# A change to a kernel

A Trainium2 kernel in raw Bass for eight cores. Each change is traced through the code before it is run; then its result is given, and at the end why.

## The inputs

From the reference program:

~~~python
kernel_name = 'mk_adaln_d1_jaxref_1024_7c2897'
def setup_inputs(seed: int = 0):
    np.random.seed(seed)
    _w = jnp.asarray
    def _L0_attn_setup():
        import jax, jax.numpy as jnp
        import numpy as np
        B, L, D = (4, 4096, 1024)
        NEG_BIG = -1e+30
        def log_g(x):
            return jnp.where(x >= 0.0, jnp.log(jax.nn.relu(x) + 0.5), -jax.nn.softplus(-x))
        key = jax.random.key(seed)
        ks = jax.random.split(key, 4)
        std = np.sqrt(2.0 / D)
        x = jax.random.normal(ks[0], (B, L, D), dtype=jnp.float32)
        W_f = jax.random.normal(ks[1], (D, D), dtype=jnp.float32) * std
        W_i = jax.random.normal(ks[2], (D, D), dtype=jnp.float32) * std
        W_h = jax.random.normal(ks[3], (D, D), dtype=jnp.float32) * std
        b_f = jnp.zeros((D,), dtype=jnp.float32)
        b_i = jnp.zeros((D,), dtype=jnp.float32)
        b_h = jnp.zeros((D,), dtype=jnp.float32)
        return {'x': x, 'W_f': W_f, 'b_f': b_f, 'W_i': W_i, 'b_i': b_i, 'W_h': W_h, 'b_h': b_h}
    _L0_attn_in = _L0_attn_setup()
    def _L0_ffn_setup():
        import jax, jax.numpy as jnp
        import numpy as np
        QB = 127.0
        EPS = 1e-05
        def _ste(x, q):
            return x + jax.lax.stop_gradient(q - x)
        def bitlinear(x, W, b):
            w_scale = jnp.clip(jnp.mean(jnp.abs(W)), EPS, None)
            Wq = _ste(W, jnp.clip(jnp.round(W / w_scale), -1.0, 1.0) * w_scale)
            x_scale = jnp.clip(jnp.max(jnp.abs(x), axis=-1, keepdims=True), EPS, None)
            xq = _ste(x, jnp.clip(jnp.round(x * (QB / x_scale)), -QB - 1.0, QB) * (x_scale / QB))
            return jnp.einsum('bnd,hd->bnh', xq, Wq) + b
        key = jax.random.key(seed)
        k0, k1, k2 = jax.random.split(key, 3)
        B, N, D = (8, 4096, 1024)
        H = int(D * 4.0)
        x = jax.random.normal(k0, (B, N, D), dtype=jnp.float32)
        W1 = jax.random.normal(k1, (H, D), dtype=jnp.float32) * 0.02
        b1 = jnp.zeros((H,), dtype=jnp.float32)
        W2 = jax.random.normal(k2, (D, H), dtype=jnp.float32) * 0.02
        b2 = jnp.zeros((D,), dtype=jnp.float32)
        return {'x': x, 'W1': W1, 'b1': b1, 'W2': W2, 'b2': b2}
    _L0_ffn_in = _L0_ffn_setup()
    _L0_c = _w((lambda *s: np.random.randn(*s).astype(np.float32) * 0.05)(8, 1024))
    _L0_wmod = _w((lambda *s: np.random.randn(*s).astype(np.float32) * 0.05)(1024, 6 * 1024) * (1024 ** -0.5))
    _d = {
        "L0_attn_x": _L0_attn_in["x"],
        "L0_attn_W_f": _L0_attn_in["W_f"],
        "L0_attn_b_f": _L0_attn_in["b_f"],
        "L0_attn_W_i": _L0_attn_in["W_i"],
        "L0_attn_b_i": _L0_attn_in["b_i"],
        "L0_attn_W_h": _L0_attn_in["W_h"],
        "L0_attn_b_h": _L0_attn_in["b_h"],
        "L0_ffn_W1": _L0_ffn_in["W1"],
        "L0_ffn_b1": _L0_ffn_in["b1"],
        "L0_ffn_W2": _L0_ffn_in["W2"],
        "L0_ffn_b2": _L0_ffn_in["b2"],
        "L0_c": _L0_c,
        "L0_wmod": _L0_wmod,
    }
    _x0 = _d["L0_attn_x"]
    _d["L0_attn_x"] = jax.random.normal(jax.random.fold_in(jax.random.key(seed), 1), (8, 2048, 1024), dtype=_x0.dtype)
    del _x0
    return _d
~~~

## The kernel

This version passes the check below. Parts that the changes do not touch are left out, as marked.

~~~python
import numpy as np
import concourse.bass as bass
import concourse.mybir as mybir
from concourse.bass_utils import run_bass_kernel_spmd
F32 = mybir.dt.float32
BF16 = mybir.dt.bfloat16
F16 = mybir.dt.float16
FP8 = mybir.dt.float8e4
U16 = mybir.dt.uint16
AF = mybir.ActivationFunctionType
ALU = mybir.AluOpType
AX = mybir.AxisListType
B, L, D, HID = 8, 2048, 1024, 4096
KC = D // 128
HC = HID // 128
NT = 512
T = L // NT
NP = HC // 2
RING = 12
PRE = 15
# ... lines 21 to 32 left out
def stream_jobs():
    jobs = [("mod", j) for j in range(PRE, 24)]
    n, m = 0, 24
    for half in range(2, 7):
        for c in ABS_PLAN[half]:
            if c == "m":
                jobs.append(("mod", m))
                m += 1
            else:
                jobs.append(("abs", 0, n))
# ... lines 43 to 58 stand in the diff
            s = n % 10
        elif n < t2:
            s = (n - t1) % 5
        else:
            s = (0, 1, 2, 3, 4, 10, 11)[(n - t2) % 7]
# ... lines 64 to 69 left out
def bank_users():
    users = [("st", 0, 0), ("st", 0, 1)]
    for q in range(4 * 2 * T):
        users += [("mix", q, gi) for gi in range(3)]
        t, e = q // 8, q % 8
        if e == (5 if t == 0 else 4) and t < 3:
# ... lines 76 to 89 stand in the diff
    nc = bass.Bass("TRN2", target_bir_lowering=False)
    def din(name, shape, dt=F32):
        return nc.dram_tensor(name, shape, dt, kind="ExternalInput").ap()
    xL = din("xL", [T, 128, KC * NT])
# ... lines 94 to 101 left out
    w2qd = nc.dram_tensor("w2qd", [KC, 128, HC * 128], FP8, kind="Internal").ap()
    def sb(name, shape, dt):
        return nc.alloc_sbuf_tensor(name, shape, dt).ap()
    X = sb("X", [128, T * KC * NT], BF16)
    HS = [sb("HS0", [128, KC * NT], BF16), sb("HS1", [128, KC * NT], BF16)]
    W1Q = sb("W1Q", [128, HC * 1024], FP8)
    RG = [sb("RG%d" % i, [128, 1024], F32) for i in range(5)]
    R = sb("R", [128, 44 * 1024], BF16)
# ... lines 110 to 114 left out
    MB = sb("MB", [128, NT], BF16)
    RB = sb("RB", [128, NT], BF16)
    MSQ = sb("MSQ", [128, NT], F32)
    B127 = sb("B127", [128, NT], BF16)
    BS1a = sb("BS1a", [128, NT], F32)
    SX = sb("SX", [128, 4 * NT], F32)
    LMX = sb("LMX", [128, 2 * NT], BF16)
# ... lines 122 to 126 left out
    GBW = sb("GBW", [128, KC], F32)
# ... lines 128 to 140 left out
    BS1 = [BS1a, SX[:, 0:NT]]
    BS2 = [SX[:, NT:2 * NT], SX[:, 2 * NT:3 * NT]]
    MC = MSQ[:, 0:256].bitcast(BF16)
    DGB = MSQ[:, 256:512].bitcast(BF16)
    SQ = W1Q[:, 24 * 1024:32 * 1024].bitcast(BF16)
    CBC = W1Q[:, 20 * 1024:24 * 1024].bitcast(F32)
    def kib(a, b):
        return R[:, a * 512:b * 512]
    def mw(e):
        return kib(6 * e, 6 * e + 6)
    G = [kib(48, 56).bitcast(F32), kib(56, 64).bitcast(F32)]
    S = [kib(64, 72).bitcast(F32), SX[:]]
    LT = [kib(72, 80).bitcast(F32), kib(80, 88).bitcast(F32)]
    PRM = [W1Q[:, i * 4096:(i + 1) * 4096].bitcast(F32) for i in range(5)]
    PRM += [kib(48 + 4 * i, 52 + 4 * i).bitcast(F32) for i in range(10)]
    H1 = [kib(0, 32), kib(32, 64)]
# ... lines 157 to 167 stand in the diff
    BFV, BIV, BHV = CPF[:, 0:8], CPF[:, 8:16], CPF[:, 16:24]
    B1V, B2V = CPF[:, 24:56], CPF[:, 56:64]
    for col, val in ((64, EPS_LN), (65, -0.5), (66, -MAGIC), (67, 0.0)):
        nc.const_aps.register(F32, val, CPF[:, col:col + 1])
    def sem(name):
        return nc.alloc_semaphore(name)
    sCN = sem("consts")
    sON = sem("ones")
# ... lines 176 to 183 stand in the diff
    sSil = sem("silu_c")
    sCb = sem("c_copied")
    sMod = sem("mod_done")
# ... lines 187 to 190 left out
    sMn = sem("ln_mean")
    sVr = sem("ln_var")
    sRs = sem("ln_rstd")
# ... lines 194 to 198 left out
    sTh = sem("gate_sigmoid")
    sX2 = sem("x2")
    sAbA = sem("abs_act")
    sAbD = sem("abs_dve")
    sAsum = sem("abs_sum")
    sAmm = sem("abs_mm")
    sWsc = sem("w_scale")
    sTm = sem("tern_round")
    sTq = sem("tern_sign")
# ... lines 208 to 210 left out
    sDg = sem("scale_diag")
    sBc = sem("scale_bc")
    sBv = sem("scale_evac")
    sXq = sem("x_quant")
    sF1 = sem("ffn1_mm")
    sE1 = sem("ffn1_scale")
    sGe = sem("gelu")
    sHq = sem("h_quant")
    sF2 = sem("ffn2_mm")
    sO1 = sem("out_scale")
    sO2 = sem("out_add")
    def xt(t, k=None, n=1):
        o = t * KC * NT
        if k is None:
            return X[:, o:o + KC * NT]
        return X[:, o + k * NT:o + (k + n) * NT]
    def ch(buf, k, n=1):
        return buf[:, k * NT:(k + n) * NT]
    def wide(ap, n):
        return ap.rearrange("p (n c) -> p n c", n=n)
    def rep(ap, n):
        return ap.unsqueeze(1).to_broadcast([128, n, NT])
    def slot(s):
        return MODC[:, s * 8:(s + 1) * 8]
    def ring_slot(n):
        return RG[SLOT[n]]
    def ring_wait(E, n):
        E.wait_ge(sRing[SLOT[n]], 16 * SLOT_N[n])
    def item_abs(m, i):
        return job_index("abs", m, i)
    def item_tern(m, i):
        return job_index("tern", m, i)
    def wait_ring_free(E, n):
# ... lines 244 to 250 stand in the diff
        job = JOBS[p]
        if job[0] == "mod":
            E.wait_ge(sMod, job[1] + 1)
        elif job[0] == "tern":
            E.wait_ge(sTq, 32 * job[1] + job[2] + 1)
# ... lines 256 to 264 left out
    def bank(*user):
        return PS[bank_pos(*user) % 8]
    def wait_bank_free(E, *user):
# ... lines 268 to 273 left out
        elif u[0] == "st" and u[2] == 0:
            E.wait_ge(sMn, u[1] + 1)
        elif u[0] == "st":
            E.wait_ge(sVr, u[1] + 1)
        elif u[0] == "abs":
# ... lines 279 to 284 stand in the diff
            return wmodC[job[1]]
        return (w1T if job[1] == 0 else w2T)[job[2]]
    def sync_program(E):
        def load_item(n):
# ... lines 289 to 327 stand in the diff
        E.dma_start(out=wide(xt(0), KC), in_=wide(xL[0], KC)).then_inc(sX[0], 16)
        E.memset(ONB[:], 1.0)
        E.memset(ONF[:], 1.0).then_inc(sON, 1)
        E.wait_ge(sPr[5], 16)
        E.dma_start(out=mw(0), in_=wmx[0]).then_inc(sMW[0], 16)
        E.wait_ge(sPr[10], 16)
        E.dma_start(out=mw(1), in_=wmx[1]).then_inc(sMW[1], 16)
# ... lines 335 to 337 left out
        E.dma_start(out=wide(xt(1), KC), in_=wide(xL[1], KC)).then_inc(sX[1], 16)
        for e in range(4, KC):
            E.dma_start(out=mw(e), in_=wmx[e]).then_inc(sMW[e], 16)
        ring_wait(E, job_index("mod", 20))
        E.dma_start(out=wide(xt(2), KC), in_=wide(xL[2], KC)).then_inc(sX[2], 16)
        E.wait_ge(sMix, 3 * 10)
        E.dma_start(out=wide(xt(3), KC), in_=wide(xL[3], KC)).then_inc(sX[3], 16)
        def tern_round(m, i):
            n = item_tern(m, i)
            ring_wait(E, n)
            E.wait_ge(sWsc, m + 1)
            E.tensor_scalar(ring_slot(n), ring_slot(n), WSI[:, m:m + 1], MAGIC,
# ... lines 350 to 356 stand in the diff
            for i in range(4):
                tern_round(1, 4 * d + i)
            if d >= 1:
                store_w2q(d - 1)
        store_w2q(KC - 1)
    def tensor_program(E):
        def stats(n, src):
            slot_sq = SQ if n < 5 else HS[(n % 4) % 2]
            b0, b1 = (bank("st", n, 0), bank("st", n, 1)) if n < 5 else (PS[6], PS[7])
            if n < 5:
                wait_bank_free(E, "st", n, 0)
            for k in range(KC):
                E.matmul(b0[:, :], ONB[:], ch(src, k), start=(k == 0), stop=(k == KC - 1))
            if n < 5:
                wait_bank_free(E, "st", n, 1)
            E.wait_ge(sSq, 2 * n + 2)
            for k in range(KC):
                i = E.matmul(b1[:, :], ONB[:], ch(slot_sq, k), start=(k == 0),
                             stop=(k == KC - 1))
            i.then_inc(sSt, 1)
        def abs_sum(m):
            b = bank("abs") if m == 0 else PS[6]
            if m == 0:
                wait_bank_free(E, "abs")
            E.wait_ge(sAsum, m + 1)
            E.matmul(b[:, 0:1], ONF[:], ASUM[:, m:m + 1], start=True,
                     stop=True).then_inc(sAmm, 1)
        def max_transposes(c):
            t = bank("tp") if c == 0 else PS[6]
            if c == 0:
                wait_bank_free(E, "tp")
            E.wait_ge(sMc, c + 1)
            for b in range(4):
                i = E.matmul(t[:, b * 128:(b + 1) * 128], MC[:, b * 128:(b + 1) * 128],
                             IDB[:], start=True, stop=True)
            i.then_inc(sTp, 1)
        def scale_bcast(c):
            b0, b1 = (bank("bc", 0), bank("bc", 1)) if c == 0 else (PS[6], PS[7])
            if c == 0:
                wait_bank_free(E, "bc", 0)
                wait_bank_free(E, "bc", 1)
            E.wait_ge(sDg, c + 1)
            E.matmul(b0[:, :], ONB[:], DGB[:], start=True, stop=True)
            E.matmul(b1[:, :], ONF[:], DGF[c][:], start=True, stop=True).then_inc(sBc, 1)
        def mix_group(q):
# ... lines 402 to 404 left out
            for gi in range(3):
                wait_bank_free(E, "mix", q, gi)
                b = bank("mix", q, gi)
                for k in range(KC):
                    if e == 0 and gi == 0:
                        E.wait_ge(sHh, 8 * t + k + 1)
                    i = E.matmul(b[:, :],
                                 mw(e)[:, gi * 1024 + k * 128:gi * 1024 + (k + 1) * 128],
                                 ch(HS[t % 2], k), start=(k == 0), stop=(k == KC - 1))
                i.then_inc(sMix, 1)
        def ffn1_pair(t, p):
            g = NP * t + p
            bank = 2 * (g % 3)
            if g >= 3:
                E.wait_ge(sE1, g - 2)
# ... lines 420 to 427 stand in the diff
                E.wait_ge(sXq, 2 * (t + 1))
            for c in range(2):
                hc = 2 * p + c
                for k in range(KC):
                    i = E.matmul(PS[bank + c][:, :],
# ... lines 433 to 452 stand in the diff
        E.wait_ge(sX[0], 16)
        stats(0, xt(0))
        for q in range(8 * T):
            t, e = q // 8, q % 8
            mix_group(q)
            if e == (5 if t == 0 else 4) and t < 3:
                stats(t + 1, xt(t + 1))
# ... lines 460 to 469 stand in the diff
            if p == 1:
                E.wait_ge(sBv, 1)
                E.wait_ge(sX2, 16)
                stats(5, xt(1))
            if p == 9:
                E.wait_ge(sMn, 6)
                E.wait_ge(sVr, 6)
                max_transposes(1)
            if p == 12:
                scale_bcast(1)
        for p in range(NP):
            ffn1_pair(1, p)
            if p == 3:
                E.wait_ge(sBv, 2)
# ... lines 484 to 520 stand in the diff
        E.dma_start(out=IDF[:], in_=idn).then_inc(sCN, 16)
        E.wait_ge(sCN, 48)
        E.activation(CBC, CBC, AF.Silu).then_inc(sSil, 1)
        def squares(n, half, src):
            slot_sq = SQ if n < 5 else HS[(n % 4) % 2]
            if 1 <= n < 5:
                E.wait_ge(sSt, n)
            E.activation(ch(slot_sq, 4 * half, 4), src, AF.Square).then_inc(sSq, 1)
        def mean(n):
            E.wait_ge(sSt, n + 1)
            if n >= 1:
                E.wait_ge(sNa, n)
            b = bank("st", n, 0) if n < 5 else PS[6]
            E.activation(MB[:], b[:, :], AF.Identity, scale=1.0 / D)
            E.activation(MSQ[:], b[:, :], AF.Square, scale=1.0 / D).then_inc(sMn, 1)
        def rstd(n):
            E.wait_ge(sVr, n + 1)
            E.activation(MSQ[:], MSQ[:], AF.Ln, bias=EPS_LN).then_inc(sA, ca.up())
            E.wait_ge(sA, ca.n)
            E.activation(RB[:], MSQ[:], AF.Exp, scale=-0.5).then_inc(sRs, 1)
        def evac(q):
            h, e, i = q // 4, q % 8, q % 4
            if i == 0 and h >= 2:
                E.wait_ge(sX2, 4 * (h - 1))
            E.wait_ge(sMix, 3 * q + 1)
            E.activation(ch(S[h % 2], i), bank("mix", q, 0)[:, :], AF.Softplus, scale=-1.0,
                         bias=NBF[:, e:e + 1]).then_inc(sEvA, 1)
            E.wait_ge(sMix, 3 * q + 2)
            E.activation(ch(LT[h % 2], i), bank("mix", q, 1)[:, :], AF.Softplus, scale=-1.0,
                         bias=NBI[:, e:e + 1]).then_inc(sEvA, 1)
            E.wait_ge(sMix, 3 * q + 3)
            E.activation(ch(G[h % 2], i), bank("mix", q, 2)[:, :], AF.Identity,
                         bias=BHP[:, e:e + 1]).then_inc(sEvA, 1)
        def gate_sig(h):
            E.wait_ge(sD, h + 1)
            E.activation(S[h % 2], S[h % 2], AF.Sigmoid, scale=-1.0)
            E.activation(LT[h % 2], G[h % 2], AF.Sigmoid, bias=-0.5).then_inc(sTh, 1)
# ... lines 558 to 562 left out
        def tern_sign(m, i):
            n = item_tern(m, i)
            E.wait_ge(sTm, 32 * m + i + 1)
            if m == 0:
                if i == 20:
                    E.wait_ge(sCb, 1)
# ... lines 569 to 580 stand in the diff
            E.wait_ge(sBc, c + 1)
            b0, b1 = (bank("bc", 0), bank("bc", 1)) if c == 0 else (PS[6], PS[7])
            E.activation(b127, b0[:, :], AF.Identity)
            E.activation(bs[:], b1[:, :], AF.Identity).then_inc(sBv, 1)
        def gelu_pair(t, p):
            g = NP * t + p
# ... lines 587 to 593 stand in the diff
                E.activation(ch(H1[t % 2], hc), ch(ET[g % 2], c), AF.Gelu,
                             bias=B1V[:, hc:hc + 1]).then_inc(sGe, 1)
        E.wait_ge(sX[0], 16)
        squares(0, 0, xt(0, 0, 4))
        squares(0, 1, xt(0, 4, 4))
        mean(0)
        rstd(0)
        n_abs = 0
        n_tern = 0
        for h in range(2 * T):
            t, s = h // 2, h % 2
            for i in range(4):
                evac(4 * h + i)
                if t == 0 and s == 1 and i < 2:
                    if i == 0:
                        E.wait_ge(sX[1], 16)
                    squares(1, i, xt(1, 4 * i, 4))
                if t in (1, 2) and s == 0 and i in (0, 2):
                    if i == 0:
                        E.wait_ge(sX[t + 1], 16)
                    squares(t + 1, i // 2, xt(t + 1, 2 * i, 4))
                if h == 5 and i in (0, 2):
                    if i == 0:
                        E.wait_ge(sX2, 8)
# ... lines 618 to 627 stand in the diff
                    if h == 6:
                        rstd(4)
                    if h >= 1:
                        gate_sig(h - 1)
                    if 2 <= h < 7:
                        for r in range(ABS_PLAN[h].count("a")):
                            while ABS_KIND[n_abs] != "a":
# ... lines 635 to 646 stand in the diff
        E.wait_ge(sX2, 16)
        squares(5, 0, xt(1, 0, 4))
        squares(5, 1, xt(1, 4, 4))
        for p in range(NP):
            gelu_pair(0, p)
            if p < 10:
                tern_sign(0, 12 + 2 * p)
                tern_sign(0, 13 + 2 * p)
# ... lines 655 to 657 left out
            if p == 1:
                mean(5)
            if p == 2:
                rstd(5)
            if p == 11:
                scale_evac(1, BS1[1], B127X)
        for p in range(NP):
            gelu_pair(1, p)
            if p < 10:
                abs_item(1, 12 + 2 * p)
# ... lines 668 to 701 stand in the diff
        def small(i):
            i.then_inc(sV, q_.up())
        def settle():
# ... lines 705 to 710 left out
        def mod_col(j):
            if j < PRE:
                E.wait_ge(sPr[j], 16)
                w = PRM[j]
            else:
                ring_wait(E, job_index("mod", j))
                w = ring_slot(job_index("mod", j))
            c = CBG if j >= 40 else CBC
            E.scalar_tensor_tensor(w[:], w[:], 1.0, c, ALU.mult, ALU.mult,
                                   accum_out=MODC[:, j:j + 1]).then_inc(sMod, 1)
        def var(n):
            E.wait_ge(sMn, n + 1)
            b = bank("st", n, 1) if n < 5 else PS[7]
            E.scalar_tensor_tensor(MSQ[:], b[:, :], 1.0 / D, MSQ[:], ALU.mult,
                                   ALU.subtract).then_inc(sVr, 1)
        def norm_sub(n, half, src):
            buf = HS[(n % 4) % 2]
            E.wait_ge(sRs, n + 1)
            small(E.tensor_tensor(wide(ch(buf, 4 * half, 4), 4), wide(src, 4), rep(MB, 4),
                                  ALU.subtract))
        def norm_mul(n, half, last):
            buf = HS[(n % 4) % 2]
            settle()
            i = E.tensor_tensor(wide(ch(buf, 4 * half, 4), 4), wide(ch(buf, 4 * half, 4), 4),
# ... lines 735 to 739 left out
        def affine(n, k, mul, add, done):
            c = ch(HS[(n % 4) % 2], k)
            E.tensor_scalar(c, c, mul[:, k:k + 1], add[:, k:k + 1], ALU.mult,
                            ALU.add).then_inc(done, 1)
        def sign_floor(dst, src, extra):
            small(E.tensor_scalar(dst[:], src, 0.0, 2.0, ALU.is_ge, ALU.mult))
            small(E.tensor_scalar(TMPa[:], src, -1.0, None, ALU.mult))
            settle()
            small(E.tensor_scalar(dst[:], dst[:], -1.0, extra, ALU.add, ALU.mult))
# ... lines 749 to 761 left out
        def gate_scan(h):
# ... lines 763 to 768 left out
            if t < 3:
                settle()
                small(E.tensor_copy(KL[:, e:e + 4], wide(G[h % 2], 4)[:, :, NT - 1]))
        def gate_x2(h):
# ... lines 773 to 776 left out
            for i in range(4):
                x = xt(t, e + i)
                E.scalar_tensor_tensor(x, ch(G[h % 2], i), GAN[:, e + i:e + i + 1], x, ALU.mult,
                                       ALU.add).then_inc(sX2, 1)
# ... lines 781 to 785 left out
        def abs_total(m):
            if m == 0:
                wait_abs(E, m, ABS_KIND.rindex("d"))
                wait_abs(E, m, ABS_KIND.rindex("a"))
            else:
                wait_abs(E, m, 31)
            E.tensor_reduce(ASUM[:, m:m + 1], ABS[m][:], AX.X, ALU.add).then_inc(sAsum, 1)
        def w_scale(m):
            E.wait_ge(sAmm, m + 1)
            b = bank("abs") if m == 0 else PS[6]
            small(E.tensor_scalar(WSV[:, m:m + 1], b[:, 0:1], 1.0 / (HID * D), EPS_Q,
                                  ALU.mult, ALU.max))
            settle()
            E.reciprocal(WSI[:, m:m + 1], WSV[:, m:m + 1]).then_inc(sWsc, 1)
        mc_ = Count()
        def combine(c, mx):
            settle()
            if c >= 1:
                E.wait_ge(sTp, c)
                E.wait_ge(sBc, c)
            E.tensor_tensor(MC, mx[:, 0:NT], mx[:, NT:2 * NT], ALU.max).then_inc(sMc, mc_.up())
        def scales(c, m):
# ... lines 808 to 810 left out
            b = bank("tp") if c == 0 else PS[6]
# ... lines 812 to 826 left out
            E.tensor_tensor(wide(DGF[c], 4), IDF[:].unsqueeze(1).to_broadcast([128, 4, 128]),
# ... lines 828 to 835 left out
        def h2_norm(n, half):
            t = n - 4
            norm_sub(n, half, xt(t, 4 * half, 4))
            norm_mul(n, half, half == 1)
            if half == 0:
                settle()
            else:
                E.wait_ge(sNa, n + 1)
            for k in range(4 * half, 4 * half + 4):
                affine(n, k, CB1, slot(3), sH2)
        def magnitude(dst, src):
            small(E.tensor_scalar(dst.bitcast(U16), src.bitcast(U16), 0x7FFF, None,
                                  ALU.bitwise_and))
        def h2_max(n):
            buf = HS[(n % 4) % 2]
            tmp = SQ[:, 0:2 * NT] if n == 4 else AB
            E.wait_ge(sH2, 8 * (n - 3))
            E.wait_ge(sMc, mc_.n)
            settle()
            magnitude(LMX[:], ch(buf, 0, 2))
            for k in (2, 4, 6):
                settle()
                magnitude(tmp, ch(buf, k, 2))
                settle()
                small(E.tensor_tensor(LMX[:], LMX[:], tmp, ALU.max))
        def x_quant(t, c):
            E.wait_ge(sBv, c + 1)
            quant(HS[t % 2], 0, B127X, sXq)
            quant(HS[t % 2], 4, B127X, sXq)
        def ffn1_evac(t, p):
            g = NP * t + p
# ... lines 867 to 872 stand in the diff
            E.wait_ge(sGe, 2 * (NP * t + p + 1))
            settle()
            if p == 0:
                E.wait_ge(sMc, mc_.n)
            magnitude(MX if p == 0 else AB, ch(H1[t % 2], 2 * p, 2))
        def h_max(t, p):
            if p >= 1:
                settle()
                small(E.tensor_tensor(MX, MX, AB, ALU.max))
        def ffn1_step(t, p):
            if p >= 2:
                h_mag(t, p - 2)
            ffn1_evac(t, p)
            if p >= 2:
                h_max(t, p - 2)
        def ffn1_rest(t):
            for p in (NP - 2, NP - 1):
                h_mag(t, p)
                h_max(t, p)
        def h_quant(t, c, k):
# ... lines 893 to 905 stand in the diff
                                   ALU.add).then_inc(sO2, 1)
        def plan(h, lo, hi):
            d = sum(ABS_PLAN[k].count("a") + ABS_PLAN[k].count("d") for k in range(2, h))
            m = 24 + sum(ABS_PLAN[k].count("m") for k in range(2, h))
            for n, c in enumerate(ABS_PLAN[h]):
                if c == "m":
                    if lo <= n < hi:
                        mod_col(m)
# ... lines 914 to 918 left out
        def ln1_norm(n):
            for half in range(2):
                norm_sub(n, half, xt(n, 4 * half, 4))
                norm_mul(n, half, half == 1)
                if half == 0:
                    settle()
                else:
                    E.wait_ge(sNa, n + 1)
                for k in range(4 * half, 4 * half + 4):
                    affine(n, k, CA1, slot(0), sHh)
        E.wait_ge(sSil, 1)
        for j in range(6):
            mod_col(j)
        var(0)
        for j in range(6, 9):
            mod_col(j)
        for half in range(2):
            norm_sub(0, half, xt(0, 4 * half, 4))
            norm_mul(0, half, half == 1)
        for j in range(9, 16):
            mod_col(j)
# ... lines 940 to 944 left out
            affine(0, k, CA1, slot(0), sHh)
        for h in range(1, 2 * T):
# ... lines 947 to 956 stand in the diff
                sign_floor(GAN, slot(2), -1.0)
                E.tensor_tensor(GAN[:], GAN[:], TMPa[:], ALU.mult).then_inc(sGa, 1)
                gate_x2(0)
            elif h < 6:
                if s == 1:
                    var(t + 1)
                    plan(h, 0, 1)
                    ln1_norm(t + 1)
# ... lines 965 to 978 left out
            elif h == 6:
                var(4)
                plan(6, 0, 2)
                h2_norm(4, 0)
                h2_norm(4, 1)
                gate_v(5)
# ... lines 985 to 1000 stand in the diff
            ffn1_step(0, p)
            if p == 2:
                var(5)
            if p == 3:
                h2_norm(5, 0)
            if p == 4:
                h2_norm(5, 1)
            if p == 5:
                h2_max(5)
                combine(1, LMX)
# ... lines 1011 to 1016 left out
            if p == 9:
                scales(1, 0)
            if p == 10:
                gate_x2(7)
            if p == 12:
                x_quant(1, 1)
        ffn1_rest(0)
        combine(2, MX)
        for p in range(NP):
            ffn1_step(1, p)
            if p == 3:
# ... lines 1028 to 1040 stand in the diff
        small(E.tensor_tensor(GB[:], GB[:], TMPa[:], ALU.mult))
        settle()
# ... lines 1043 to 1084 stand in the diff
        block.scalar(scalar_program)
        block.tensor(tensor_program)
        block.gpsimd(gpsimd_program)
    return nc
_NC_CACHE = None
def kernel(L0_attn_x, L0_attn_W_f, L0_attn_b_f, L0_attn_W_i, L0_attn_b_i,
# ... lines 1091 to 1121 left out
    def cols(v, n):
        return v.reshape(n, 128).T
    constv = np.broadcast_to(np.array([EPS_LN, 1.0, -MAGIC, 0.0], np.float32), (128, 4))
    in_maps = []
    for b in range(B):
        m = dict(shared)
        m["xL"] = np.ascontiguousarray(
            x[b].T.reshape(KC, 128, T, NT).transpose(2, 1, 0, 3).reshape(T, 128, KC * NT))
# ... lines 1130 to 1138 left out
    for b in range(B):
        oi = np.asarray(res.results[b]["out_img"], dtype=np.float32)
        outs.append(np.ascontiguousarray(oi.reshape(D, L).T))
    return np.stack(outs, axis=0)
~~~

## The check

Each version is built for the chip and then run in the instruction-level simulator with its race detector on. The run must end, and the outputs must be finite and agree with the reference within bounds. A version can fail by a data race, a semaphore race, a deadlock, NaN or inf, wrong values, a read of memory that it has not written, or a refusal by the build. The simulator fills memory that was never written with NaN and refuses most reads of bytes that still belong to an earlier tile.

## Change 1, to the kernel above

~~~diff
--- before.py
+++ after.py
@@ -43,16 +43,15 @@
                 n += 1
     jobs += [("tern", 0, i) for i in range(32)]
     jobs += [("abs", 1, i) for i in range(32)]
-    jobs += [("tern", 1, i) for i in range(4)]
-    for i in range(8):
-        jobs += [("mod", 40 + i), ("tern", 1, 4 + i)]
-    jobs += [("tern", 1, i) for i in range(12, 32)]
+    jobs += [("tern", 1, i) for i in range(8)]
+    jobs += [("mod", 40 + i) for i in range(8)]
+    jobs += [("tern", 1, i) for i in range(8, 32)]
     return jobs
 JOBS = stream_jobs()
 def job_index(kind, *args):
     return JOBS.index((kind,) + args)
 def slot_table():
-    t1, t2 = job_index("tern", 0, 0), job_index("tern", 1, 0)
+    t1, t2 = job_index("tern", 0, 0), job_index("mod", 40)
     slots, count, prev, last = [], [], [], {}
     for n in range(len(JOBS)):
         if n < t1:
@@ -76,14 +75,16 @@
             users += [("st", t + 1, 0), ("st", t + 1, 1)]
         if q == 8 * 2 + 7:
             users += [("st", 4, 0), ("st", 4, 1)]
-        if q == 8 * 3 + 3:
+        if q == 8 * 3 + 6:
             users += [("abs",)]
-        if q == 8 * 3 + 6:
-            users += [("tp",)]
         if q == 8 * 3 + 7:
-            users += [("bc", 0), ("bc", 1)]
+            users += [("tp",), ("bc", 0), ("bc", 1)]
     return users
 USERS = bank_users()
+def ffn2_order():
+    return [(2 * ph + t, 4 * half + d) for ph in range(2) for half in range(2)
+            for t in range(2) for d in range(4)]
+F2ORDER = ffn2_order()
 def bank_pos(*user):
     return USERS.index(user)
 def build_nc():
@@ -157,11 +158,12 @@
     ET = [kib(64, 68).bitcast(F32), kib(68, 72).bitcast(F32)]
     MX, AB = kib(72, 74), kib(74, 76)
     OT = [kib(76, 78).bitcast(F32), kib(78, 80).bitcast(F32)]
-    W2S = [kib(80, 84).bitcast(FP8), kib(84, 88).bitcast(FP8)]
+    W2S = [kib(80, 84).bitcast(FP8), kib(84, 88).bitcast(FP8),
+           kib(64, 68).bitcast(FP8), kib(68, 72).bitcast(FP8)]
     CBG = kib(76, 80).bitcast(F32)
     B127X = LMX[:, 0:NT]
     RG += [W1Q[:, i * 4096:(i + 1) * 4096].bitcast(F32) for i in range(5)]
-    RG += ET
+    RG += [HS[1][:, 0:2048].bitcast(F32), HS[1][:, 2048:4096].bitcast(F32)]
     DGF = [kib(72, 74).bitcast(F32)] + [SX[:, 3 * NT:4 * NT]] * 7
     PSALL = nc.alloc_psum_tensor("PS", [128, 8 * NT], F32).ap()
     PS = [PSALL[:, i * NT:(i + 1) * NT] for i in range(8)]
@@ -176,8 +178,8 @@
     sX = [sem("x_tile%d" % t) for t in range(T)]
     sMW = [sem("mw%d" % e) for e in range(KC)]
     sRing = [sem("ring%d" % i) for i in range(RING)]
-    sWs = [sem("w2q_store%d" % i) for i in range(2)]
-    sWl = [sem("w2q_load%d" % i) for i in range(2)]
+    sWs = [sem("w2q_store%d" % i) for i in range(4)]
+    sWl = [sem("w2q_load%d" % i) for i in range(4)]
     sOD = [sem("out_dma%d" % i) for i in range(2)]
     sV = sem("dve_chain")
     sA = sem("act_chain")
@@ -244,7 +246,7 @@
         p = SLOT_PREV[n]
         if p is None:
             if SLOT[n] >= 10:
-                E.wait_ge(sGe, 64)
+                E.wait_ge(sF1, 2 * NP)
             elif SLOT[n] >= 5:
                 E.wait_ge(sMod, PRE)
             return
@@ -279,6 +281,8 @@
             E.wait_ge(sWsc, 1)
         elif u[0] == "tp":
             E.wait_ge(sDg, 1)
+    def ffn2_bank(n):
+        return PS[(n + 4) % 6 if n < 16 else (n - 14) % 6]
     def job_source(n):
         job = JOBS[n]
         if job[0] == "mod":
@@ -289,39 +293,38 @@
             wait_ring_free(E, n)
             E.dma_start(out=ring_slot(n), in_=job_source(n)).then_inc(sRing[SLOT[n]], 16)
         def store_out(n):
-            t, d = n // KC, n % KC
+            t, d = F2ORDER[n]
             E.wait_ge(sO2, n + 1)
             E.dma_start(out=out_img[d][:, t * NT:(t + 1) * NT],
                         in_=OT[n % 2]).then_inc(sOD[n % 2], 16)
-        def load_w2q(n):
-            d = n % KC
-            E.wait_ge(sF2, n - 1)
-            E.wait_ge(sWs[d % 2], 16 * (KC // 2))
-            E.dma_start(out=W2S[n % 2], in_=w2qd[d]).then_inc(sWl[n % 2], 16)
+        def load_w2q(d):
+            E.wait_ge(sF2, 13 + d if d < 4 else 17 + d)
+            if d in (2, 3):
+                E.wait_ge(sGe, 128)
+            E.wait_ge(sWs[d % 4], 16 * (1 + d // 4))
+            E.dma_start(out=W2S[d % 4], in_=w2qd[d]).then_inc(sWl[d % 4], 16)
         E.dma_start(out=CBC, in_=cB).then_inc(sCN, 16)
         for j in range(PRE):
             E.dma_start(out=PRM[j], in_=wmodC[j]).then_inc(sPr[j], 16)
-        t2 = item_tern(1, 0)
-        for n in range(t2):
+        for n in range(item_tern(1, 16)):
             if JOBS[n] == ("mod", 16):
                 E.wait_ge(sMW[6], 16)
             load_item(n)
-        n = t2
-        for d in range(KC):
-            while n < len(JOBS) and (JOBS[n][0] == "mod" or JOBS[n][2] < 4 * (d + 1)):
-                load_item(n)
-                n += 1
-            if d >= 2:
-                store_out(d - 2)
-        store_out(KC - 2)
-        load_w2q(KC)
-        store_out(KC - 1)
-        for n in range(KC + 1, T * KC):
-            load_w2q(n)
-            if n >= KC + 2:
-                store_out(n - 2)
-        store_out(T * KC - 2)
-        store_out(T * KC - 1)
+        for d in range(4, KC):
+            for i in range(4):
+                load_item(item_tern(1, 4 * d + i))
+            store_out(d - 4)
+        for n in range(4, 16):
+            store_out(n)
+        for d in range(4):
+            load_w2q(d)
+        for n in range(16, 20):
+            store_out(n)
+        for n in range(20, 24):
+            load_w2q(n - 16)
+            store_out(n)
+        for n in range(24, 32):
+            store_out(n)
         E.wait_ge(sOD[0], 16 * (T * KC // 2))
         E.wait_ge(sOD[1], 16 * (T * KC // 2))
     def gpsimd_program(E):
@@ -350,7 +353,7 @@
                             ALU.mult, ALU.add).then_inc(sTm, 1)
         def store_w2q(d):
             E.wait_ge(sTq, 32 + 4 * (d + 1))
-            E.dma_start(out=w2qd[d], in_=W2S[d % 2]).then_inc(sWs[d % 2], 16)
+            E.dma_start(out=w2qd[d], in_=W2S[d % 4]).then_inc(sWs[d % 4], 16)
         for i in range(32):
             tern_round(0, i)
         for d in range(KC):
@@ -420,8 +423,8 @@
             else:
                 E.wait_ge(sEvA, 96)
                 E.wait_ge(sBv, 1)
-            if bank == 4 and t >= 2:
-                E.wait_ge(sO1, 8 * (t - 1))
+            if t == 2 and p < 3:
+                E.wait_ge(sO1, (14, 16, 12)[p])
             if t == 0:
                 E.wait_ge(sTq, 2 * p + 2)
             if p == 0:
@@ -433,20 +436,20 @@
                                  W1Q[:, hc * 1024 + k * 128:hc * 1024 + (k + 1) * 128],
                                  ch(HS[t % 2], k), start=(k == 0), stop=(k == KC - 1))
             i.then_inc(sF1, 1)
-        def ffn2_group(t, d):
-            n = KC * t + d
-            if n >= 2:
-                E.wait_ge(sO1, n - 1)
-            if d < 2 and t < 3:
-                E.wait_ge(sE1, (30, 48, 63)[t])
-            if t == 0:
+        def ffn2_group(n):
+            t, d = F2ORDER[n]
+            if n % 16 < 6:
+                E.wait_ge(sE1, 32 * (n // 16) + 30 + n % 16 // 2)
+            else:
+                E.wait_ge(sO1, n - 5)
+            if n < 16:
                 E.wait_ge(sTq, 32 + 4 * (d + 1))
             else:
-                E.wait_ge(sWl[n % 2], 16 * ((n - KC) // 2 + 1))
+                E.wait_ge(sWl[d % 4], 16 * (1 + d // 4))
             for kc in range(HC):
                 if d == 0 and kc % 4 == 0:
                     E.wait_ge(sHq, 8 * t + kc // 4 + 1)
-                i = E.matmul(PS[4 + n % 2][:, :], W2S[n % 2][:, kc * 128:(kc + 1) * 128],
+                i = E.matmul(ffn2_bank(n)[:, :], W2S[d % 4][:, kc * 128:(kc + 1) * 128],
                              ch(H1[t % 2], kc), start=(kc == 0), stop=(kc == HC - 1))
             i.then_inc(sF2, 1)
         E.wait_ge(sON, 1)
@@ -460,10 +463,9 @@
             if q == 23:
                 E.wait_ge(sX2, 8)
                 stats(4, xt(0))
-            if q == 27:
+            if q == 30:
                 abs_sum(0)
-            if q == 30:
-                max_transposes(0)
+        max_transposes(0)
         scale_bcast(0)
         for p in range(NP):
             ffn1_pair(0, p)
@@ -484,37 +486,52 @@
                 max_transposes(2)
             if p == 6:
                 scale_bcast(2)
-        E.wait_ge(sBv, 3)
-        abs_sum(1)
-        E.wait_ge(sWsc, 2)
-        E.wait_ge(sX2, 24)
-        stats(6, xt(2))
-        for t in range(T):
-            for d in range(KC):
-                ffn2_group(t, d)
-                if t < 2 and d == 0:
-                    E.wait_ge(sMn, 7 + t)
-                    E.wait_ge(sVr, 7 + t)
-                    max_transposes(3 + 2 * t)
-                if t < 2 and d == 1:
-                    scale_bcast(3 + 2 * t)
-                if t < 2 and d == 3:
-                    E.wait_ge(sBv, 4 + 2 * t)
-                    max_transposes(4 + 2 * t)
-                if t < 2 and d == 4:
-                    scale_bcast(4 + 2 * t)
-                if t == 2 and d == 0:
-                    E.wait_ge(sBv, 7)
-                    max_transposes(7)
-                if t == 2 and d == 1:
-                    scale_bcast(7)
-            if t < 2:
-                for p in range(NP):
-                    ffn1_pair(t + 2, p)
-                    if t == 0 and p == 12:
-                        E.wait_ge(sBv, 5)
-                        E.wait_ge(sX2, 32)
-                        stats(7, xt(3))
+            if p == 12:
+                E.wait_ge(sBv, 3)
+                abs_sum(1)
+        for n in range(16):
+            ffn2_group(n)
+            if n == 0:
+                E.wait_ge(sWsc, 2)
+                max_transposes(3)
+            if n == 1:
+                scale_bcast(3)
+            if n == 3:
+                E.wait_ge(sBv, 4)
+                E.wait_ge(sX2, 24)
+                stats(6, xt(2))
+            if n == 7:
+                E.wait_ge(sMn, 7)
+                E.wait_ge(sVr, 7)
+                max_transposes(4)
+            if n == 8:
+                scale_bcast(4)
+            if n == 10:
+                E.wait_ge(sBv, 5)
+                E.wait_ge(sX2, 32)
+                stats(7, xt(3))
+            if n == 14:
+                E.wait_ge(sMn, 8)
+                E.wait_ge(sVr, 8)
+                max_transposes(5)
+            if n == 15:
+                scale_bcast(5)
+        for p in range(NP):
+            ffn1_pair(2, p)
+        for p in range(NP):
+            ffn1_pair(3, p)
+            if p == 3:
+                E.wait_ge(sBv, 6)
+                max_transposes(6)
+            if p == 6:
+                scale_bcast(6)
+        for n in range(16, 32):
+            ffn2_group(n)
+            if n == 16:
+                E.wait_ge(sBv, 7)
+                max_transposes(7)
+            if n == 17:
+                scale_bcast(7)
     def scalar_program(E):
         ca = Count()
         E.dma_start(out=CPF[:], in_=cpack).then_inc(sCN, 16)
@@ -569,12 +586,14 @@
                 dst = W1Q[:, i * 1024:(i + 1) * 1024]
             else:
                 d = i // 4
-                dst = W2S[d % 2][:, (i % 4) * 1024:(i % 4 + 1) * 1024]
+                dst = W2S[d % 4][:, (i % 4) * 1024:(i % 4 + 1) * 1024]
                 if i % 4 == 0:
                     E.wait_ge(sX2, 32)
                     if d >= 2:
-                        E.wait_ge(sF2, d - 1)
-                        E.wait_ge(sWs[d % 2], 16 * (d // 2))
+                        E.wait_ge(sGe, 64)
+                    if d >= 4:
+                        E.wait_ge(sF2, d + 1)
+                        E.wait_ge(sWs[d % 4], 16)
             E.activation(dst, ring_slot(n), AF.Sign, bias=-MAGIC,
                          saturate=False).then_inc(sTq, 1)
         def scale_evac(c, bs, b127):
@@ -587,7 +606,7 @@
             if p == 0 and t == 1:
                 E.wait_ge(sX2, 32)
             if p == 0 and t >= 2:
-                E.wait_ge(sF2, 8 * (t - 1))
+                E.wait_ge(sF2, 12 if t == 2 else 16)
             E.wait_ge(sE1, g + 1)
             for c in range(2):
                 hc = 2 * p + c
@@ -618,10 +637,10 @@
                     squares(4, i // 2, xt(0, 2 * i, 4))
                 if h == 6 and i == 0:
                     mean(4)
-                if h == 1 and i == 2:
-                    mean(1)
-                    rstd(1)
-                if i == 1:
+                if i == 1 and h < 7:
+                    if h == 1:
+                        mean(1)
+                        rstd(1)
                     if t in (1, 2) and s == 1:
                         mean(t + 1)
                         rstd(t + 1)
@@ -635,12 +654,12 @@
                                 n_abs += 1
                             abs_item(0, n_abs)
                             n_abs += 1
-                    if h == 7:
-                        for n in range(4):
-                            tern_sign(0, n)
+        gate_sig(6)
+        for n in range(4):
+            tern_sign(0, n)
+        scale_evac(0, BS1[0], B127X)
         for n in range(4, 8):
             tern_sign(0, n)
-        scale_evac(0, BS1[0], B127X)
         gate_sig(7)
         for n in range(8, 12):
             tern_sign(0, n)
@@ -668,34 +687,35 @@
                 abs_item(1, 13 + 2 * p)
             if p == 5:
                 scale_evac(2, BS2[0], B127[:])
-            if p in (11, 12):
-                if p == 11:
-                    E.wait_ge(sX2, 24)
-                squares(6, p - 11, xt(2, 4 * (p - 11), 4))
-        tern_sign(1, 0)
-        tern_sign(1, 1)
+            if p >= 14:
+                tern_sign(1, 2 * (p - 14))
+                tern_sign(1, 2 * (p - 14) + 1)
+        for n in range(4, 12):
+            tern_sign(1, n)
+        scale_evac(3, BS2[1], B127[:])
+        for n in range(12, 16):
+            tern_sign(1, n)
+        E.wait_ge(sX2, 24)
+        squares(6, 0, xt(2, 0, 4))
+        squares(6, 1, xt(2, 4, 4))
         mean(6)
-        tern_sign(1, 2)
-        tern_sign(1, 3)
         rstd(6)
-        for d in range(1, KC):
-            for i in range(4):
-                tern_sign(1, 4 * d + i)
-                if d == 2 and i == 1:
-                    scale_evac(3, BS2[1], B127[:])
-                if d == 5 and i == 1:
-                    scale_evac(4, BS1[0], B127X)
+        for n in range(16, 32):
+            tern_sign(1, n)
+        scale_evac(4, BS1[0], B127X)
+        E.wait_ge(sTq, 64)
+        E.wait_ge(sX2, 32)
+        squares(7, 0, xt(3, 0, 4))
+        squares(7, 1, xt(3, 4, 4))
+        mean(7)
+        rstd(7)
+        scale_evac(5, BS1[1], B127X)
         for p in range(NP):
             gelu_pair(2, p)
-            if p in (7, 8):
-                squares(7, p - 7, xt(3, 4 * (p - 7), 4))
-            if p == 13:
-                mean(7)
-        rstd(7)
-        scale_evac(5, BS2[0], B127[:])
-        scale_evac(6, BS1[1], B127X)
         for p in range(NP):
             gelu_pair(3, p)
+            if p == 5:
+                scale_evac(6, BS2[0], B127[:])
         scale_evac(7, BS2[1], B127[:])
     def vector_program(E):
         q_ = Count()
@@ -867,6 +887,9 @@
             E.wait_ge(sF1, g + 1)
             if g >= 2:
                 E.wait_ge(sGe, 2 * (g - 1))
+            if g in (32, 33):
+                E.wait_ge(sF2, 16)
+                E.wait_ge(sWs[g % 2 + 2], 32)
             E.tensor_tensor(wide(ET[g % 2], 2), wide(PSALL[:, 1024 * (g % 3):1024 * (g % 3) + 1024], 2),
                             rep(BS1[t % 2], 2), ALU.mult).then_inc(sE1, 1)
         def h_mag(t, p):
@@ -893,13 +916,13 @@
             if k == 0:
                 E.wait_ge(sBv, c + 1)
             quant(H1[t % 2], 4 * k, B127, sHq)
-        def out_evac(t, d):
-            n = KC * t + d
+        def out_evac(n):
+            t, d = F2ORDER[n]
             o = OT[n % 2]
             E.wait_ge(sF2, n + 1)
             if n >= 2:
                 E.wait_ge(sOD[n % 2], 16 * (n // 2))
-            E.scalar_tensor_tensor(o, PS[4 + n % 2][:, :], GBW[:, d:d + 1], BS2[t % 2][:],
+            E.scalar_tensor_tensor(o, ffn2_bank(n)[:, :], GBW[:, d:d + 1], BS2[t % 2][:],
                                    ALU.mult, ALU.mult).then_inc(sO1, 1)
             E.wait_ge(sO1, n + 1)
             E.scalar_tensor_tensor(o, xt(t, d), B2G[:, d:d + 1], o, ALU.add,
@@ -947,10 +970,10 @@
             t, s = h // 2, h % 2
             gate_sub(h - 1)
             if h == 1:
+                var(1)
+                ln1_norm(1)
                 gate_v(0)
                 gate_scan(0)
-                var(1)
-                ln1_norm(1)
                 for j in range(16, 24):
                     mod_col(j)
                 E.wait_ge(sMod, 24)
@@ -985,16 +1008,16 @@
                 gate_scan(5)
                 gate_x2(5)
                 plan(6, 2, 10)
+                h2_max(4)
+                combine(0, LMX)
                 abs_total(0)
             else:
-                h2_max(4)
                 w_scale(0)
-                combine(0, LMX)
+                scales(0, 0)
+                x_quant(0, 0)
                 gate_v(6)
                 E.tensor_copy(CBG, CBC).then_inc(sCb, 1)
-                scales(0, 0)
                 gate_sub(7)
-                x_quant(0, 0)
         gate_scan(6)
         settle()
         for p in range(NP):
@@ -1028,13 +1051,16 @@
                 scales(2, 1)
             if 7 <= p < 15:
                 h_quant(0, 2, p - 7)
-        abs_total(1)
+            if p == 11:
+                abs_total(1)
+            if p == 13:
+                w_scale(1)
         ffn1_rest(1)
-        w_scale(1)
-        var(6)
-        E.wait_ge(sRs, 7)
         combine(3, MX)
-        for j in range(40, 48):
+        for j in range(40, 44):
+            mod_col(j)
+        scales(3, 1)
+        for j in range(44, 48):
             mod_col(j)
         E.wait_ge(sMod, 48)
         sign_floor(GB, slot(5), 1.0)
@@ -1043,42 +1069,52 @@
         small(E.tensor_tensor(B2G[:], GB[:], B2V, ALU.mult))
         small(E.tensor_scalar(GBW[:], GB[:], WSV[:, 1:2], None, ALU.mult))
         settle()
-        for t in range(T):
-            for d in range(KC):
-                if t < 2 and d == 1:
-                    scales(3 + 2 * t, 1)
-                if t < 2 and d == 4:
-                    scales(4 + 2 * t, 0)
-                if t == 2 and d == 1:
-                    scales(7, 1)
-                out_evac(t, d)
-                if t < 2 and d == 0:
-                    h2_norm(6 + t, 0)
-                if t < 2 and d == 1:
-                    h2_norm(6 + t, 1)
-                if t < 2 and d == 2:
-                    h2_max(6 + t)
-                    combine(4 + 2 * t, LMX)
-                if t < 2 and d in (3, 4, 5):
-                    h_quant(t + 1, 3 + 2 * t, d - 3)
-                if t < 2 and d == 6:
-                    x_quant(2 + t, 4 + 2 * t)
-                if t < 2 and d == 7:
-                    h_quant(t + 1, 3 + 2 * t, 3)
-                if t == 2 and 2 <= d < 6:
-                    h_quant(3, 7, 2 * d - 4)
-                    h_quant(3, 7, 2 * d - 3)
-            if t < 2:
-                for p in range(NP):
-                    ffn1_step(t + 2, p)
-                    if p in (3, 5, 7, 9):
-                        h_quant(t + 1, 3 + 2 * t, 4 + (p - 3) // 2)
-                    if t == 0 and p == 14:
-                        var(7)
-                ffn1_rest(t + 2)
-                if t == 0:
-                    E.wait_ge(sRs, 8)
-                combine(5 + 2 * t, MX)
+        for n in range(16):
+            if n < 4:
+                h_quant(1, 3, 2 * n)
+                h_quant(1, 3, 2 * n + 1)
+            if n == 4:
+                var(6)
+            out_evac(n)
+            if n in (4, 5):
+                h2_norm(6, n - 4)
+            if n == 6:
+                h2_max(6)
+                combine(4, LMX)
+            if n == 7:
+                scales(4, 0)
+            if n == 9:
+                x_quant(2, 4)
+            if n == 10:
+                var(7)
+            if n in (11, 12):
+                h2_norm(7, n - 11)
+            if n == 13:
+                h2_max(7)
+                combine(5, LMX)
+            if n == 14:
+                scales(5, 0)
+        for p in range(NP):
+            ffn1_step(2, p)
+            if p == 1:
+                x_quant(3, 5)
+        ffn1_rest(2)
+        combine(6, MX)
+        for p in range(NP):
+            ffn1_step(3, p)
+            if p == 3:
+                scales(6, 1)
+            if 7 <= p < 15:
+                h_quant(2, 6, p - 7)
+        ffn1_rest(3)
+        combine(7, MX)
+        for n in range(16, 32):
+            if n == 17:
+                scales(7, 1)
+            out_evac(n)
+            if 17 <= n < 21:
+                h_quant(3, 7, 2 * (n - 17))
+                h_quant(3, 7, 2 * (n - 17) + 1)
     with nc.Block() as block:
         block.sync(sync_program)
         block.vector(vector_program)
~~~

### Trace

1. The diff in order.
- `JOBS`/`slot_table`: mods 40..47 come after tern 1,0..7; `t2` moves to `mod 40`.
- `bank_users`: `abs` after q=30, `tp` and `bc` after q=31. New `F2ORDER`.
- `W2S` grows to four buffers; 2 and 3 lie on kib 64..72, which is `ET`. Ring slots 10 and 11 move from `ET` to `HS[1]`.
- `sWs`, `sWl` become four each; the slot 10/11 first wait becomes `sF1`.
- Sync: new load and store order, new `load_w2q` waits. GpSimd: `d % 4`.
- Tensor: new FFN2 banks (0..5), new waits, moved `stats`, `max_transposes`, `scale_bcast`.
- Scalar: signs, squares and scale evacuations moved. Vector: an ET wait at g=32,33 and a new phase order.

2. FFN2 order by hand. n=0..3 is t0 d0..3, 4..7 is t1 d0..3, 8..11 is t0 d4..7, 12..15 is t1 d4..7. n=16..19, 20..23, 24..27 and 28..31 repeat this for t2 and t3. So `W2S[0]` holds d=0, then d=4, then reloaded d=0, then reloaded d=4.

3. Are the FFN2 PSUM banks free? `(n + 4) % 6` gives bank 4 at n=0. The last FFN1 pair there is g=29, and the wait is `sE1 >= 30`. n=2 takes bank 0 (g=30) with 31; n=4 takes bank 2 (g=31) with 32. From n=6, `sO1 >= n - 5` covers group n-6. FFN1 g=32 takes banks 4,5, last used by n=12,13, wait 14; g=33 takes 0,1 (n=14,15), wait 16; g=34 takes 2,3 (n=10,11), wait 12. At n=16 bank 2 was g=61, wait 62; n=18 is bank 4, g=62, wait 63; n=20 is bank 0, g=63, wait 64. All match.

4. Do ring slots 10 and 11 collide with `HS[1]`? Each is 2048 bf16 columns, 1024 F32, so together they fill its 4096 columns. First fill waits `sF1 >= 32`, after FFN1 t=1 has read the buffer. Scalar's `squares(7)` waits `sTq >= 64`, so every sign has read its slot; mods there precede terns reusing the slots. This closes.

5. Does `W2S[2..3]` collide with `ET`? Signs with d>=2 wait `sGe >= 64`, so tiles 0 and 1 are through. At g=32, Vector waits `sF2 >= 16` and `sWs[2] >= 32`; at g=33, `sWs[3] >= 32`. Those counts are the stores of d=2 with d=6, and d=3 with d=7. Loads of d=2 and 3 wait `sGe >= 128`. Ordered.

6. Can the new order deadlock? Tern 11 takes slot 4, last held by mod 44, which Vector runs after `scales(3, 1)`. That needs `max_transposes(3)` after n=0, which of the signs needs only `sTq >= 36`: signs 0..3, loaded before the mods. `scale_bcast(3)` after n=1 needs signs to 7, also before them. Sign 16 (d=4) waits `sF2 >= 5`, and n=4 needs `h_quant(1, 3, ...)`, issued at n<4. Sign 28 waits `sF2 >= 8`; n=7 asks `sO1 >= 2`. `out_evac(4)` needs `sOD[0] >= 32`, hence `store_out(2)`, which sync issues after loading terns 24..27; those slots wait for signs near 17..20, which need `sF2 >= 6`. n=5 uses bank 3 without any output evacuation. No cycle appears.

7. Moved statistics. `max_transposes(3)` reuses PS[6] after `abs_sum(1)`, behind `sWsc >= 2`. `stats(6)` waits `sBv >= 4`, and `stats(7)` waits `sBv >= 5`; the following transposes wait `sMn` and `sVr`. `MC` and `DGB` lie in `MSQ`: `combine(4)` follows `norm_sub(6)`, which waits `sRs >= 7`, so MSQ has been read. `mean(7)` waits for `stats(7)`, behind `sBv >= 5`, so scale chunk 4 is through. `BS1[1]` rewritten by `scale_evac(5)` was last read by FFN1 t=1, behind `sTq >= 64` and the earlier gelus. These hold.

8. H1 reuse: `gelu_pair(2, 0)` waits `sF2 >= 12`, after n=8..11 read `H1[0]`; `gelu_pair(3, 0)` waits 16. Closed by those counts.

9. Buffers 0 and 1 at signing: d=4 waits `sF2 >= 5` (n=4, the second reader of d=0) and `sWs[0] >= 16` (the store of d=0). d=5 is alike with 6. This closes both readers.

10. Now the reload. `load_w2q(0)` writes `W2S[0]` by DMA. Its readers before that are Tensor's n=8 and n=12, and the GpSimd store of d=4: `E.dma_start(out=w2qd[d], in_=W2S[d % 4]).then_inc(sWs[d % 4], 16)`. The waits are `sF2 >= 13`, which covers n=12, and `E.wait_ge(sWs[d % 4], 16 * (1 + d // 4))`, which for d=0 is 16. The store of d=0 alone gives 16; the store of d=4 brings 32. Does any wait cover the store of d=4?

11. Candidates. Sync runs `store_out(4..15)` first, so it has `sO2 >= 16`, which follows Vector's output evacuations and Tensor's groups. Neither waits on `sWs[0]`. Scalar asks `sWs[0] >= 16` only, before signing d=4. Vector's waits at 32 are on `sWs[2]` and `sWs[3]`, and come after `out_evac(15)`; sync does not wait on anything later than that before load 0. `sWs[0] >= 32` occurs only in `load_w2q(4)`, afterwards. The replaced code asked `16 * (KC // 2)`, all stores of its buffer.

12. Could queue order help? The store goes out on GpSimd, the load on Sync. The Trainium skill's DMA page says nothing orders DMAs across the 16 engines, and that the author's only ordering is the full completion semaphore. So the read of `W2S[0]` for d=4 and the load's write are unordered. `load_w2q(1)` has the same hole: `sWs[1] >= 16` against the store of d=5, which needs 32. For d=2 and 3 the hole is closed through `sGe >= 128`, whose chain passes g=32 and g=33.

13. Weighing. Banks, ET, HS[1] and H1 are guarded, and no cycle was found. The faults are the write-after-read pairs on `W2S[0]` and `W2S[1]`. In time the stores likely finish long before, so wrong values are unlikely, but no wait orders them and the race detector is on. The forecast is a data race at the reload of w2q blocks 0 and 1.

Verdict before the run: it fails with a data race (chance of passing: 10 in 100).

### Result

The version failed with a data race.

~~~text
RaceCondition: Single-core race (core 0)
WRITE(R) without proper synchronization with prior op WRITE(R) which is Activation instruction #161, but this WRITE is only synchronized with Activation instructions through #153.
Prior Instruction I-2280 : ACT Activation out=[dt.float32@R_set+18432:[[22528, 128], [1, 2048]]] in=[dt.float32@R_set+12288:[[22528, 128], [1, 2048]], -0.5, 1, 0] func=ActivationFunctionType.Sigmoid  update:S[gate_sigmoid]++1
Current Instruction I-853 : DVE TensorTensor out=[dt.float32@R_set+18432:[[22528, 128], [1, 512]]] in=[dt.float32@IDF_set:[[128, 128], [0, 4], [1, 128]], dt.float32@STR_set:[[4, 128], [1, 4], [0, 128]]] op=AluOpType.mult  update:S[scale_diag]++1
~~~

## Trying a fix

DVE's write of `DGF[0]` in `scales(0, 0)` is unordered after ACT #161, the second Sigmoid of `gate_sig(6)`; DVE is synchronized only through ACT #153. Offset 18432 in float32 is kib 72, so `DGF[0]` is the head of `LT[0]`. The change put `scales(0, 0)` before `gate_v(6)`, which must consume that half first; a bare wait would lose its data. Moving `gate_v(6)` and the `CBG` copy ahead supplies both orders. Step 10's reload needs 32 on `sWs`. Two wait cycles also remain: `rstd(6)` needs `var(6)` behind `out_evac(3)`, whose `store_out(1)` follows tern 23's load into slot 2, freed by sign 16 after `rstd(6)`; and group 20 needs `sHq >= 32`, while its last quants follow `out_evac(20)`.

~~~diff
--- before.py
+++ after.py
@@ -302,5 +302,5 @@
             if d in (2, 3):
                 E.wait_ge(sGe, 128)
-            E.wait_ge(sWs[d % 4], 16 * (1 + d // 4))
+            E.wait_ge(sWs[d % 4], 32)
             E.dma_start(out=W2S[d % 4], in_=w2qd[d]).then_inc(sWl[d % 4], 16)
         E.dma_start(out=CBC, in_=cB).then_inc(sCN, 16)
@@ -1014,8 +1014,8 @@
             else:
                 w_scale(0)
+                gate_v(6)
+                E.tensor_copy(CBG, CBC).then_inc(sCb, 1)
                 scales(0, 0)
                 x_quant(0, 0)
-                gate_v(6)
-                E.tensor_copy(CBG, CBC).then_inc(sCb, 1)
                 gate_sub(7)
         gate_scan(6)
@@ -1074,5 +1074,5 @@
                 h_quant(1, 3, 2 * n)
                 h_quant(1, 3, 2 * n + 1)
-            if n == 4:
+            if n == 3:
                 var(6)
             out_evac(n)
@@ -1112,8 +1112,8 @@
             if n == 17:
                 scales(7, 1)
-            out_evac(n)
             if 17 <= n < 21:
                 h_quant(3, 7, 2 * (n - 17))
                 h_quant(3, 7, 2 * (n - 17) + 1)
+            out_evac(n)
     with nc.Block() as block:
         block.sync(sync_program)
~~~

`gate_v(6)` again precedes the overwrite of `LT[0]`, and each reload waits for both stores of its buffer. `var(6)` at n=3 no longer stands behind `out_evac(3)`, so sign 16 can proceed; the last quants precede `out_evac(20)`. The new waits close no cycle that the printed lines show. The remaining risk is a further race in the many moved phases, or in helpers whose bodies are left out; passing is somewhat more likely than not. Chance of passing: 66 in 100.

The patched version passed the check.

The run confirms that the patched version passes; it was not run on a chip. No run tested a hunk alone, so the two wait cycles and the reload gap rest on the code. The patch cures the reported fault, giving up the placement of `scales(0, 0)` and `x_quant(0, 0)` ahead of `gate_v(6)`. That `gate_v(6)` "must consume that half first", and carries the wait, is a guess at its left-out body.

## Why change 1 failed

The rule comes from the message and the code: two engines' writes to shared bytes need a wait between them, and a result must be read before its bytes are reused.

Before the change Vector ran `gate_v(6)` ahead of `scales(0, 0)`, likely with the wait on `sTh` (its body is left out). Scalar also ran `gate_sig(6)` in the middle of the last evacuations, where the change puts it after them.

The other faults, found by reading, fall under two rules. A reload issued on another queue than the store must be ordered after the last store that reads its buffer, for instance by a direct wait or a chain of waits on that store's full count. An engine cannot wait for work whose inputs it issues, itself or through other queues, only after that wait.

A chip could be harmed: the Trainium skill's architecture page says engines run in parallel unless a semaphore orders them. A late sigmoid can overwrite the diagonal before the broadcast matmul; an early one loses its first 512 columns before `gate_v(6)`, likely their reader.

The trace in hindsight. Right outcome, wrong cause: steps 10 to 13 blamed `W2S[0]` and `W2S[1]`; the run stopped at `LT[0]`/`DGF[0]`, which no step tested. That W2S gap stands in the code of the failing version (16 against 32), but no run showed it; the patched version waits for 32.

Step 6, "No cycle appears", is false by the code. It follows sign 16 to group 4 but leaves out `rstd(6)`, which stands before that sign on Scalar and closes the first cycle. It does not look at group 20, where the second one lies. No run showed either hang; the patched version moves `var(6)` to n=3 and the last quants before `out_evac(20)`.

Step 13, "no cycle was found", repeats this: there are two.

To carry over. When a change moves a producer ahead of a step that carried a wait, list every alias of its output buffer and check which wait still separates the users. With reordered queues, follow each store and slot wait back through the program order of every engine.
